# A change to a kernel

A Trainium2 kernel in raw Bass. Each change is traced through the code before it is run; then its result is given, and at the end why.

## The inputs

From the reference program:

~~~python
kernel_name = 'mk_adj_ffn_d1_adj_r2_957d17'
_drawn_inputs = setup_inputs
def setup_inputs(seed: int=0):
    np.random.seed(seed)
    _w = jnp.asarray
    def _rec_inputs():
        import jax
        import jax.numpy as jnp
        _gk = jax.random.key(seed)
        x = -0.0002928 + 1 * jax.random.normal(jax.random.fold_in(_gk, 1), (4096, 256), jnp.float32)
        _a = jax.random.bernoulli(jax.random.fold_in(_gk, 2), 0.000488281, (4096, 4096))
        _a = jnp.logical_or(_a, jnp.swapaxes(_a, -1, -2))
        _a = jnp.logical_or(_a, jnp.eye(4096, dtype=bool))
        _af = _a.astype(jnp.float32)
        _af = _af * jax.random.uniform(jax.random.fold_in(_gk, 3), (4096, 4096), jnp.float32, 0.05, 5.41998)
        adj = _af
        return (x, adj)
    x, adj = _rec_inputs()
    def _L0_gnn_setup():
        import jax, jax.numpy as jnp
        import numpy as np
        N = 4096
        D = 256
        EPS = 1e-12
        key = jax.random.key(seed)
        k1, k2 = jax.random.split(key)
        cur = jax.random.normal(k1, (N, D), dtype=jnp.float32)
        incidence_m = jax.random.normal(k2, (N, N), dtype=jnp.float32)
        return {'cur': cur, 'incidence_m': incidence_m}
    _L0_gnn_all = _L0_gnn_setup()
    _L0_gnn_in = {k: v for k, v in _L0_gnn_all.items() if k in ()}
    del _L0_gnn_all
    def _L0_ffn_setup():
        import jax, jax.numpy as jnp
        import numpy as np
        D_MODEL = 256
        DFF = 1024
        E = 8
        K = 2
        B, N = (2, 1024)
        key = jax.random.key(seed)
        ks = jax.random.split(key, 6)
        x = jax.random.normal(ks[0], (B, N, D_MODEL), dtype=jnp.float32)
        router_w = jax.random.normal(ks[1], (E, D_MODEL), dtype=jnp.float32) * 0.01
        lim1 = float(np.sqrt(6.0 / (D_MODEL + DFF)))
        w1_all = jax.random.uniform(ks[2], (E, DFF, D_MODEL), minval=-lim1, maxval=lim1, dtype=jnp.float32)
        w2_all = jax.random.uniform(ks[3], (E, D_MODEL, DFF), minval=-lim1, maxval=lim1, dtype=jnp.float32)
        b1_all = jax.random.normal(ks[4], (E, DFF), dtype=jnp.float32) * 0.01
        b2_all = jax.random.normal(ks[5], (E, D_MODEL), dtype=jnp.float32) * 0.01
        return {'x': x, 'router_w': router_w, 'w1_all': w1_all, 'b1_all': b1_all, 'w2_all': w2_all, 'b2_all': b2_all}
    _L0_ffn_all = _L0_ffn_setup()
    _L0_ffn_in = {k: v for k, v in _L0_ffn_all.items() if k in ('router_w', 'w1_all', 'b1_all', 'w2_all', 'b2_all')}
    del _L0_ffn_all
    return {'x': x, 'adj': adj, 'L0_ffn_router_w': _L0_ffn_in['router_w'], 'L0_ffn_w1_all': _L0_ffn_in['w1_all'], 'L0_ffn_b1_all': _L0_ffn_in['b1_all'], 'L0_ffn_w2_all': _L0_ffn_in['w2_all'], 'L0_ffn_b2_all': _L0_ffn_in['b2_all']}
def setup_inputs(seed=0):
    import zlib
    import numpy as np
    out = dict(_drawn_inputs(seed))
    spreads = {}
    factors = {'L0_ffn_b1_all': 8.0, 'L0_ffn_b2_all': 8.0}
    for name, (base, spread) in spreads.items():
        noise = np.random.default_rng([zlib.crc32(name.encode()), seed]).standard_normal(out[name].shape)
        drawn = base * np.exp(spread * noise) if base else spread * noise
        out[name] = jnp.asarray(drawn.astype(out[name].dtype))
    for name, factor in factors.items():
        out[name] = (out[name] * factor).astype(out[name].dtype)
    return out
~~~

## The kernel

This version passes the check below. Parts that the changes do not touch are left out, as marked.

~~~python
from contextlib import ExitStack
import concourse.bass as bass
from concourse import mybir
P = 128
F32 = mybir.dt.float32
F16 = mybir.dt.float16
BF16 = mybir.dt.bfloat16
I32 = mybir.dt.int32
ALU = mybir.AluOpType
ACT = mybir.ActivationFunctionType
AX = mybir.AxisListType.X
N, D, DFF, E, K = 4096, 256, 1024, 8, 2
NT = N // P
NPAIR = NT // 2
NQ = NT // 4
UJ = NT // 2
UNIT = UJ * P
DC = D // P
FC = DFF // P
EPS = 1e-5
LNG = 4
LNT = NT // LNG
TT = 256
# ... lines 24 to 36 left out
CUR_UP, ADJ_UP, W_UP, H_UP = 2.0 ** 8, 2.0 ** 4, 2.0 ** 8, 2.0 ** 4
W_LOADED = 2 * 16
CONSTS = 12
SX = 264
def moe_gnn_kernel(nc, x, adj_u, w_all, b1_t, b2_r, rw_t, out):
    with ExitStack() as ctx:
# ... lines 43 to 53 left out
        xall = Wf[:, 0:2 * NT * D].bitcast(F32).rearrange("p (t d) -> p t d", t=NT)
        upper = Wf[:, HE * EW:E * EW]
        adj_sb = upper[:, 0:4 * 2 * UNIT].bitcast(F32).rearrange("p (k n) -> p k n", k=4)
# ... lines 57 to 62 left out
        mu = [parts[2 * b:2 * b + 2] for b in range(4)]
        high = [parts[8 + 2 * b:10 + 2 * b] for b in range(2)]
# ... lines 65 to 67 left out
        R = sb("R", [P, NT * SX + NT * D], F16)
        ch = R[:, 0:NT * SX].rearrange("p (t d) -> p t d", t=NT)
        cl = R[:, NT * SX:].rearrange("p (t d) -> p t d", t=NT)
# ... lines 71 to 82 left out
        assert at <= NT * (SX + D)
# ... lines 84 to 96 left out
        mask_sums = sb("mask_sums", [P, 2, SX])
# ... lines 98 to 105 left out
        stats = sb("stats", [P, NT, 6])
        mv = sb("mv", [P, NT, 2])
        rstd = sb("rstd", [P, NT])
        shift = sb("shift", [P, NT])
        var = sb("var", [P, NT])
        root = sb("root", [P, NT])
        newton = sb("newton", [P, NT])
        cnt = sb("cnt", [P, 2])
# ... lines 114 to 153 left out
        ti = sb("ti", [1, TILES])
        past, pj = (a[0:1, 0:(TILES - EARLY) * E].rearrange("p (t e) -> p t e", e=E) for a in (
            num[:, :, :].rearrange("p u d -> p (u d)"), mask_sums[:, :, :].rearrange("p u d -> p (u d)")))
        te = sb("te", [1, TILES])
        tr = sb("tr", [1, TILES])
        tile_expert = sb("tile_expert", [1, TILES], I32)
        tile_row = sb("tile_row", [1, TILES], I32)
        listed = sb("listed", [P, TILES, SUB, 2], I32)
        mark = sb("mark", [P, HE])
        tok = [sb(f"tok{b}", [P, SUB], I32) for b in range(2)]
        dest = [sb(f"dest{b}", [P, SUB], I32) for b in range(2)]
        gate = [sb(f"gate{b}", [P, SUB]) for b in range(2)]
# ... lines 166 to 171 stand in the diff
        early_xT = PS[:, 7, :].bitcast(F16)
        logits = PS[:, 6, 0:4 * E].rearrange("p (u e) -> p u e", u=4)
        rank = PS[:, 6, 4 * E:8 * E]
        rank_u = rank.rearrange("p (u e) -> p u e", u=4)
        total = PS[:, 6, 8 * E:9 * E]
        h1 = [PS[:, q, :] for q in range(4)]
        yp = [PS[:, 4, :], PS[:, 5, :]]
        last_yp = [PS[:, 4, :], PS[:, 6, :]]
        xT = [PS[:, 6, :].bitcast(F16), PS[:, 7, :].bitcast(F16)]
        adj_in = [sem(f"adj_in{k}") for k in range(4)]
        x_all_in = [sem(f"x_all_in{g}") for g in range(LNG)]
        x_in = sem("x_in")
# ... lines 184 to 195 left out
        stats_ready = sem("stats_ready")
        ln_ready = [sem(f"ln_ready{g}") for g in range(LNG)]
        ch_ready = sem("ch_ready")
        cl_ready = sem("cl_ready")
        high_ready = sem("high_ready")
        positive_ready = sem("positive_ready")
        mask_ready = sem("mask_ready")
        low_ready = sem("low_ready")
        scaled_ready = sem("scaled_ready")
        u_ready = sem("u_ready")
        mask_done = sem("mask_done")
        low_done = sem("low_done")
        acc_done = sem("acc_done")
        cnt_ready = sem("cnt_ready")
        cnt_log_ready = sem("cnt_log_ready")
        cnt_root_ready = sem("cnt_root_ready")
        diag_ready = sem("diag_ready")
        spread_ready = sem("spread_ready")
        scale_row_ready = sem("scale_row_ready")
        hscale_ready = sem("hscale_ready")
        mask_sums_ready = sem("mask_sums_ready")
# ... lines 217 to 219 left out
        x_var_ready = sem("x_var_ready")
        x_log_ready = sem("x_log_ready")
        x_root_ready = sem("x_root_ready")
# ... lines 223 to 249 left out
        def wait(eng, s, value):
            if isinstance(value, int) and value <= 0:
                return
            eng.wait_ge(s, value)
        def waits_apart(eng, *pairs):
            pairs = [(s, v if isinstance(v, int) else eng.to_reg(v)) for s, v in pairs]
            if not all(isinstance(v, int) for _, v in pairs):
# ... lines 257 to 259 left out
        def split_parts(c):
            v, half = c % 2, c // 2 % 2
            if c >= HE * NCH:
                return stage_h[:, v, :], stage_l[:, v, :]
            return tuple(W_mats[:, 2 * (c // NCH) + half, h, v * CH:(v + 1) * CH] for h in range(2))
        def chunks_of(t):
            return [t] if t < 4 else [4, 5] if t == 4 else [t + 1] if t < NT - 1 else []
        block = ctx.enter_context(nc.Block())
        @block.sync
        def _(sp):
            def load_unit(n):
                sp.dma_start(adj_sb[:, n % 4, :], adj_u[n // 4, n % 4]).then_inc(adj_in[n % 4], 16)
            def load_x(p):
                u = 2 * (p % 2)
                sp.dma_start(x1t[:, u:u + 2, :], x[2 * p * P:2 * (p + 1) * P, :].rearrange("(u p) d -> p u d", u=2)
                             ).then_inc(x_in, 16)
            def load_w(c):
                sp.dma_start(stage[:, c % 2, :], w_all[:, c * CH:(c + 1) * CH]).then_inc(wchunk_in[c % 2], 16)
            def store_rows(p):
                u = 2 * (p % 2)
                rows = slice(2 * p * P, 2 * (p + 1) * P)
                sp.wait_ge(rows_low_ready, p + 1)
                sp.dma_start(xn_rows[rows, :].rearrange("(u p) d -> p u d", u=2),
                             xnt_hl[:, :, :]).then_inc(rows_out, 16)
                sp.dma_start(out[rows, :].rearrange("(u p) d -> p u d", u=2),
                             x1t[:, u:u + 2, :]).then_inc(rows_out, 16)
            x_v = x.rearrange("(t p) d -> p t d", p=P)
            for g in range(LNG):
                sp.dma_start(xall[:, g * LNT:(g + 1) * LNT, :],
                             x_v[:, g * LNT:(g + 1) * LNT, :]).then_inc(x_all_in[g], 16)
# ... lines 290 to 292 left out
            sp.dma_start(rw[:, :, :], rw_t).then_inc(small_in, 16)
            sp.dma_start(b1[:, :], b1_t).then_inc(small_in, 16)
            sp.dma_start(b2[:, :, :], b2_r.to_broadcast([P, E, D])).then_inc(small_in, 16)
            load_x(0)
            sp.wait_ge(x_in, 16)
# ... lines 298 to 300 left out
            sp.wait_ge(pads_ready, 3)
            for s in range(SUB):
                rows = slice(N + s * P, N + (s + 1) * P)
                sp.dma_start(out[rows, :], zero).then_inc(pads_out, 16)
                sp.dma_start(xn_rows[rows, :], zero.bitcast(F16)).then_inc(pads_out, 16)
            def store_split(c):
                to = w_split.rearrange("p e (m h n) -> p (e m) h n", m=2, h=2)
                i, v = c // 2 - 2 * HE, c % 2
                for h, part in enumerate((stage_h, stage_l)):
                    sp.dma_start(to[:, i, h, v * CH:(v + 1) * CH], part[:, v, :]).then_inc(wsplit_out[v], 16)
            def load_expert(e):
                for v in range(2):
                    sp.wait_ge(wsplit_out[v], 32 * (NCH // 2) * (e - HE + 1))
                if e >= 4:
                    sp.wait_ge(w_in[e % 2], W_LOADED * (e // 2 + e % 2))
                for half in range(2):
                    part = slice(half * EW // 2, (half + 1) * EW // 2)
                    sp.dma_start(W[:, e, part], w_split[:, e - HE, part]).then_inc(w_in[e % 2], 16)
            def load_list(m, b):
                j = 2 * m + b
                row = sp.value_load(tile_row[0:1, bass.ds(j, 1)], min_val=0, max_val=ROWS - TT)
                wait(sp, listed_in[b], 16 * m)
                sp.dma_start(listed[:, bass.ds(j, 1), :, :].rearrange("p a s w -> p (a s w)"),
                             table[bass.ds(row, TT), :].rearrange("(p s) w -> p (s w)", s=SUB)
                             ).then_inc(listed_in[b], 16)
            for t in range(NT):
                for h in range(2):
                    if t < NT - 2:
                        sp.wait_ge(low_ready, 2 * t + h + 1)
                        load_unit(2 * t + h + 4)
                if t % 2 and t >= 3:
                    p = (t - 3) // 2
                    store_rows(p)
                    if p + 2 < NPAIR:
                        sp.wait_ge(rows_out, 32 * (p + 1))
                        load_x(p + 2)
                for c in chunks_of(t):
                    sp.wait_ge(wlow_ready, c + 1)
                    if c >= HE * NCH:
                        store_split(c)
                    if c + 2 < NT:
                        load_w(c + 2)
                if t == NT - 2:
                    sp.wait_ge(tiles_ready, 2)
                    sp.wait_ge(table_put, 16 * (8 * EQ + 1))
                    for j in range(EARLY):
                        load_list(j // 2, j % 2)
            for b in range(2):
                sp.wait_ge(w_in[b], W_LOADED * (b + 1))
            sp.wait_ge(low_ready, 2 * NT)
# ... lines 351 to 357 stand in the diff
            sp.wait_ge(tiles_ready, 4)
            sp.wait_ge(table_put, 16 * (8 * NQ + 1))
            with sp.Fori(EARLY // 2, LAST) as m:
                load_list(m, 0)
                load_list(m, 1)
            load_list(LAST, 0)
            sp.wait_ge(y_put, 16 * SUB * TILES)
        @block.gpsimd
        def _(pool):
            pool.memset(ident[:, :], 0.0).then_inc(consts, 1)
            pool.memset(tri[:, :], 1.0).then_inc(consts, 1)
            pool.memset(ones[:, :], 1.0).then_inc(consts, 1)
            pool.memset(ch[:, :, D:D + 2], CUR_UP).then_inc(consts, 1)
# ... lines 371 to 373 left out
            pool.affine_select(out=tri[:, :], in_=tri[:, :], compare_op=ALU.is_gt, fill=0.0,
# ... lines 375 to 400 left out
            def gather(m, b):
                j = 2 * m + b
                waits_apart(pool, (tok_ready, j + 1), (xt_ready, j - 1))
                if isinstance(j, int) and j < 2:
                    pool.wait_ge(rows_out, 32 * 2 * EQ)
                    pool.wait_ge(wsplit_out[b], 32 * (E - HE) * NCH // 2)
                if isinstance(j, int) and j == EARLY:
                    pool.wait_ge(rows_out, 32 * NPAIR)
                    pool.wait_ge(pads_out, 16 * 2 * SUB)
                early = isinstance(j, int) and j < EARLY
# ... lines 411 to 414 left out
            def put(m, b):
                j = 2 * m + b
                waits_apart(pool, (y_ready, j + 1))
                for s in range(SUB):
                    if isinstance(m, int) and m == LAST:
# ... lines 420 to 436 left out
            scatter(EQ + 1)
            gather(2, 1)
            put(0, 1)
            step(3)
            with pool.Fori(4, LAST) as m:
                step(m)
            put(LAST - 2, 0)
            gather(LAST, 0)
            put(LAST - 2, 1)
            put(LAST - 1, 0)
            put(LAST - 1, 1)
            put(LAST, 0)
# ... lines 449 to 468 stand in the diff
                act.wait_ge(adj_in[n % 4], 16 * (n // 4 + 1))
# ... lines 470 to 502 stand in the diff
                if c < HE * NCH:
                    act.wait_ge(cl_ready, LNG)
                elif c >= HE * NCH + 2:
                    act.wait_ge(wsplit_out[c % 2], 32 * ((c - HE * NCH) // 2))
                act.activation(split_parts(c)[0], stage[:, c % 2, :], ACT.Copy, scale=W_UP).then_inc(whigh_ready, 1)
            def var_root(p):
                act.wait_ge(var_ready, p + 1)
                act.activation(root2[:, :], var2[:, :], ACT.Ln).then_inc(var_log_ready, 1)
                act.wait_ge(var_log_ready, p + 1)
                act.activation(root2[:, :], root2[:, :], ACT.Exp, scale=-0.5).then_inc(var_root_ready, 1)
            def rows_high(p):
                act.wait_ge(xn_ready, p + 1)
                wait(act, rows_out, 32 * p)
                act.activation(xnt_hl[:, :, 0:D], xnt[:, :, :], ACT.Copy, scale=CUR_UP).then_inc(rows_high_ready, 1)
            def copy_turned(p):
                act.wait_ge(turn_ready, p + 1)
                wait(act, logits_ready, p)
                act.activation(xnT[:, :], turned, ACT.Copy).then_inc(xnT_ready, 1)
            def exps(q):
# ... lines 522 to 545 stand in the diff
                    exps((t - 6) // 4)
# ... lines 547 to 552 stand in the diff
                if t + 1 < NT:
                    positive(t + 1, 1)
                if t % 2 and t >= 3:
                    copy_turned((t - 3) // 2)
                scale_mask_sums(t)
                if t + 1 < NT:
                    make_mask(t + 1, 1)
                if t % 2 == 0 and t >= 2:
                    var_root((t - 2) // 2)
                for c in chunks_of(t):
                    weight_high(c)
            def hidden(m, b):
                j = 2 * m + b
                e = act.value_load(tile_expert[0:1, bass.ds(j, 1)], min_val=0, max_val=E - 1)
                for q in range(4):
                    wait(act, h1_ready, 4 * j + q + 1)
                    wait(act, hl_ready, 4 * j + q - 3)
                    for f in range(2 * q, 2 * q + 2):
                        ins = act.activation(h32[:, f * TT:(f + 1) * TT],
                                             h1[q][:, (f % 2) * TT:(f % 2 + 1) * TT], ACT.Relu,
                                             scale=H_UP / (W_UP * CUR_UP), bias=b1[:, bass.ds(e * FC + f, 1)])
                    ins.then_inc(relu_ready, 1)
            def x_parts(m, b):
# ... lines 576 to 578 left out
                act.activation(xs[b], early_xT if isinstance(j, int) and j < EARLY else xT[b],
                               ACT.Copy).then_inc(xs_ready, 1)
            act.wait_ge(small_in, 48)
            act.activation(b1[:, :], b1[:, :], ACT.Copy, scale=H_UP).then_inc(b1_ready, 1)
# ... lines 583 to 609 left out
        def _(dve):
            steps = [0]
            def count_step(ins):
                steps[0] += 1
                ins.then_inc(dve_step, 1)
            def then(ins):
                count_step(ins)
# ... lines 617 to 621 left out
            dve.tensor_scalar(pads[:, :, 0], pads[:, :, 0], TT - 1, N, ALU.bitwise_and,
                              ALU.bitwise_or).then_inc(pads_ready, 1)
            dve.memset(pads[:, :, 1], 0).then_inc(pads_ready, 1)
            for b in range(2):
                count_step(dve.memset(scan[b][:, 0:4], 0.0))
            count_step(dve.memset(until[:, 0:4], float(EARLY)))
            count_step(dve.memset(taken[:, E:E + 1], 0.0))
            then(dve.tensor_copy(count[:, :], base[:, :]))
            def newton_step(y, v, a, y0, scale=1.0):
                then(dve.scalar_tensor_tensor(a, y0, -0.5 * scale, y0, ALU.mult, ALU.mult))
                then(dve.tensor_tensor(a, a, v, ALU.mult))
                return dve.scalar_tensor_tensor(y, a, 1.5, y0, ALU.add, ALU.mult)
            def group_stats(g):
# ... lines 635 to 648 stand in the diff
                                         ALU.mult).then_inc(stats_ready, 1)
            def make_low(t, h):
                n = 2 * t + h
                dve.wait_ge(high_ready, n + 1)
                wait(dve, low_done, t - 1)
                if t < 2:
# ... lines 655 to 676 stand in the diff
                w_high, w_low = split_parts(c)
                dve.scalar_tensor_tensor(w_low, stage[:, c % 2, :], W_UP, w_high, ALU.mult,
                                         ALU.subtract).then_inc(wlow_ready, 1)
            def residual(t):
                b, p = t % 2, t // 2
                dve.wait_ge(acc_done, t + 1)
                dve.wait_ge(mask_sums_ready, t + 1)
                if t == 0:
                    dve.wait_ge(pads_out, 16 * 2 * SUB)
                dve.tensor_tensor(num[:, b, 0:D + 1], acc[b][:, 0:D + 1], mask_sums[:, b, 0:D + 1],
                                  ALU.add).then_inc(num_ready, 1)
                dve.wait_ge(num_ready, t + 1)
                then(dve.reciprocal(rec[:, b:b + 1], num[:, b, D:D + 1]))
                dve.wait_ge(x_in, 16 * (p + 1))
                then(dve.scalar_tensor_tensor(x1t[:, t % 4, :], num[:, b, 0:D], rec[:, b:b + 1],
                                              x1t[:, t % 4, :], ALU.mult, ALU.add))
                count_step(dve.bn_stats(st2[:, b, :], x1t[:, t % 4, :]))
# ... lines 694 to 699 left out
            def norm_rows(p):
# ... lines 701 to 704 left out
                for u in range(2):
                    ins = dve.tensor_scalar(xnt[:, u, :], x1t[:, 2 * (p % 2) + u, :], mv2[:, u, 0:1],
                                            rs2[:, u:u + 1], ALU.subtract, ALU.mult)
                ins.then_inc(xn_ready, 1)
            def rows_low(p):
                dve.wait_ge(rows_high_ready, p + 1)
                dve.scalar_tensor_tensor(xnt_hl[:, :, D:2 * D], xnt[:, :, :], CUR_UP, xnt_hl[:, :, 0:D],
# ... lines 712 to 741 left out
            def list_places(q):
                dve.wait_ge(rank_ready, q + 1)
                then(dve.tensor_tensor(pos[:, :, :], rank_u, count[:, :].unsqueeze(1).to_broadcast([P, 4, E]),
                                       ALU.add))
                then(dve.tensor_tensor(count[:, :], count[:, :], total, ALU.add))
                then(dve.tensor_tensor(place[:, :, :, :], oh[:, :, :, :],
                                       pos[:, :, :].unsqueeze(1).to_broadcast([P, 2, 4, E]), ALU.mult))
                dve.wait_ge(table_put, 128 * q + 16)
                dve.tensor_copy(entry_gate, gates[:, :, :])
                then(dve.tensor_scalar(entry[:, :, :, 0], entry[:, :, :, 0], 4 * P, None, ALU.add))
                with nc.allow_low_precision(reason="row numbers are whole and below 2^24"):
                    dve.tensor_reduce(slots[:, :, :], place[:, :, :, :], AX, ALU.add).then_inc(slots_ready, 1)
# ... lines 754 to 762 stand in the diff
                ins.then_inc(ln_ready[g], 1)
            ends = scan[1][:, 4:4 + E]
            def run_ends():
                a, b = scan
                then(dve.tensor_tensor(b[:, 4:4 + E], a[:, 4:4 + E], a[:, 3:3 + E], ALU.add))
                then(dve.tensor_tensor(a[:, 4:4 + E], b[:, 4:4 + E], b[:, 2:2 + E], ALU.add))
                then(dve.tensor_tensor(b[:, 4:4 + E], a[:, 4:4 + E], a[:, 0:E], ALU.add))
            def find_tiles(tiles, n, past, pj, rows):
                def row_b(a):
                    return a.unsqueeze(1).to_broadcast([1, n, E])
                then(dve.tensor_tensor(past, ti[:, tiles].unsqueeze(2).to_broadcast([1, n, E]),
                                       row_b(ends[0:1, :]), ALU.is_ge))
                then(dve.tensor_tensor(pj, past, row_b(jump[0:1, :]), ALU.mult))
                then(dve.tensor_reduce(te[:, tiles], past, AX, ALU.add))
                then(dve.tensor_reduce(tr[:, tiles], pj, AX, ALU.add))
                dve.tensor_scalar(tile_expert[:, tiles], te[:, tiles], float(E - 1), None, ALU.min
                                  ).then_inc(tiles_ready, 1)
                dve.tensor_tensor(tile_row[:, tiles], rows[:, tiles], tr[:, tiles], ALU.add).then_inc(tiles_ready, 1)
            def early_tiles():
# ... lines 782 to 791 left out
                find_tiles(slice(0, EARLY), EARLY, early_past[:, :, :], early_jump[:, :, :], row0)
                dve.wait_ge(tiles_ready, 2)
                then(dve.tensor_scalar(row0[:, :], ti[:, :], taken[0:1, 0:1], float(TT), ALU.add, ALU.mult))
            def late_tiles():
# ... lines 796 to 802 left out
                find_tiles(slice(EARLY, TILES), TILES - EARLY, past, pj, row0)
# ... lines 804 to 809 left out
            def h_parts(m, b):
                j = 2 * m + b
                wait(dve, yp_ready, j - 1)
                for q in range(4):
                    s = slice(q * 512, (q + 1) * 512)
# ... lines 815 to 818 left out
            def outputs(m, b, banks=None):
# ... lines 820 to 837 left out
                bank = early_yp if isinstance(j, int) and j < EARLY else yp[b]
                dve.scalar_tensor_tensor(y32[b], bank.rearrange("p (s d) -> p s d", s=SUB),
                                         1 / (H_UP * W_UP), b2[:, bass.ds(e, 1), :].to_broadcast([P, SUB, D]),
                                         ALU.mult, ALU.add).then_inc(y_step, 1)
                dve.wait_ge(y_step, 2 * (j + 1))
                for s in range(SUB):
                    ins = dve.tensor_scalar(y_out[b][:, s, :], y32[b][:, s, :], gate[b][:, s:s + 1], None, ALU.mult)
                ins.then_inc(y_ready, 1)
            def step(m, b, more_tokens=True):
                if more_tokens:
                    tokens(m + 1, b)
                h_parts(m, b)
# ... lines 850 to 872 stand in the diff
                    first_choice((t - 6) // 4)
                if t % 4 == 3 and t >= 7:
                    second_choice((t - 7) // 4)
# ... lines 876 to 883 stand in the diff
                    add_mask(t, h)
                for h in range(2):
                    add_high(t, h)
                if t % 2 == 0 and t >= 2:
                    norm_rows((t - 2) // 2)
                if t % 4 == 1 and t >= 5:
                    less_max((t - 5) // 4)
                for c in chunks_of(t):
                    weight_low(c)
                if t == NT - 3:
                    early_tiles()
                if t == NT - 1:
                    tokens(0, 0)
                    tokens(0, 1)
            residual(NT - 1)
# ... lines 899 to 926 left out
                step(m, 1)
            step(LAST - 1, 0)
            step(LAST - 1, 1, more_tokens=False)
            step(LAST, 0, more_tokens=False)
            outputs(LAST, 0, banks=last_yp)
        @block.tensor
        def _(pe):
            warm_in = ch[:, 0:2, 0:D]
            def warm(count):
                for _ in range(count):
                    pe.matmul(turned, ident16[:, :], warm_in, start=True, stop=True)
            pe.wait_ge(consts, CONSTS)
# ... lines 939 to 953 stand in the diff
                wait(pe, high_ready, 2 * t + h + 1)
                if h == 0:
                    wait(pe, num_ready, t - 1)
                for jj in range(UJ):
                    jt = h * UJ + jj
                    pe.matmul(o, high[r % 2][h][:, jj * P:(jj + 1) * P], ch[:, jt, 0:D + 1],
                              start=(jt == 0), stop=False)
            def low_pass(q, r, h):
                t, o = 4 * q + r, acc[r % 2][:, 0:D + 1]
                wait(pe, low_ready, 2 * t + h + 1)
                for jj in range(UJ):
                    ins = pe.matmul(o, low[r % 2][h][:, jj * P:(jj + 1) * P], ch[:, h * UJ + jj, 0:D + 1],
                                    start=False, stop=False)
                if h == 1:
                    ins.then_inc(low_done, 1)
# ... lines 969 to 984 stand in the diff
                wait(pe, xnT_ready, pair)
                for u in range(2):
                    for c in range(DC):
                        s = slice(c * P, (c + 1) * P)
                        ins = pe.transpose(turned[:, u * D + c * P:u * D + (c + 1) * P], xnt[:, u, s],
                                           ident[:, :])
                ins.then_inc(turn_ready, 1)
            def router(pair, at, quad):
                wait(pe, xnT_ready, pair + 1)
                if at == 0:
                    wait(pe, z_ready, quad)
                if isinstance(pair, int) and pair == 0:
                    pe.wait_ge(small_in, 48)
                for u in range(2):
                    for c in range(DC):
                        ins = pe.matmul(logits[:, 2 * at + u, :], xnT[:, u * D + c * P:u * D + (c + 1) * P],
                                        rw[:, c, :], start=(c == 0), stop=(c == DC - 1))
                ins.then_inc(logits_ready, 1)
            def ranks(quad):
                wait(pe, sel_ready, quad + 1)
                sel_f = sel[:, :, :].rearrange("p u e -> p (u e)")
                pe.matmul(rank, tri[:, :], sel_f, start=True, stop=False)
                for d in range(1, 4):
                    pe.matmul(rank[:, d * E:4 * E], ones[:, :], sel_f[:, 0:(4 - d) * E], start=False, stop=(d == 3))
                for u in range(4):
                    ins = pe.matmul(total, ones[:, :], sel[:, u, :], start=(u == 0), stop=(u == 3))
                ins.then_inc(rank_ready, 1)
            def period(q, r):
                first = isinstance(q, int) and q == 0
                if first and r == 0:
                    for h in range(2):
                        pe.wait_ge(ch_ready, 2 * h + 2)
# ... lines 1017 to 1030 stand in the diff
                if r == 3:
                    turn(2 * q)
                high_pass(q, r, 0)
                spread_scales(q, r)
                high_pass(q, r, 1)
                if r == 1 and not first:
                    router(2 * q - 1, 1, q - 1)
                if r == 3:
                    router(2 * q, 0, q)
                low_pass(q, r, 0)
                low_pass(q, r, 1)
            def body(q):
                for r in range(4):
# ... lines 1044 to 1051 left out
            def hidden(m, b, between=None):
# ... lines 1053 to 1057 left out
                for q in range(4):
                    if isinstance(j, int) and j == 0:
                        pe.wait_ge(*((num_ready, NT - 1 + q) if q < 2 else (mask_sums_ready, NT - 3 + q)))
# ... lines 1061 to 1063 left out
                    for f in range(2 * q, 2 * q + 2):
                        o = h1[q][:, (f % 2) * TT:(f % 2 + 1) * TT]
                        for c in range(DC):
# ... lines 1067 to 1071 left out
                            ins = pe.matmul(o, w1l, x_high, start=False, stop=(c == DC - 1))
                    ins.then_inc(h1_ready, 1)
            def x_turn(m, b):
                j = 2 * m + b
                wait(pe, xg_in[b], 16 * SUB * (m + 1))
                early = isinstance(j, int) and j < EARLY
                bank = early_xT if early else xT[b]
                wait(pe, xs_ready, j if early else j - 1)
                for h in range(2):
                    for s in range(SUB):
                        for c in range(DC):
                            at = h * DC * TT + c * TT + s * P
                            ins = pe.transpose(bank[:, at:at + P],
                                               xg[b][:, s, h * D + c * P:h * D + (c + 1) * P], ident16[:, :])
                ins.then_inc(xt_ready, 1)
            def second(m, b, banks=None):
                j = 2 * m + b
                e = pe.value_load(tile_expert[0:1, bass.ds(j, 1)], min_val=0, max_val=E - 1)
                early = isinstance(j, int) and j < EARLY
                bank = early_yp if early else yp[b]
                wait(pe, y_ready, j if early else j - 1)
                for s in range(SUB):
                    for f in range(FC):
                        if s == 0 and f % 2 == 0:
                            wait(pe, hl_ready, 4 * j + f // 2 + 1)
                        fs = slice(f * TT + s * P, f * TT + (s + 1) * P)
# ... lines 1098 to 1101 left out
                        ins = pe.matmul(o, hh[b][:, fs], w2l, start=False, stop=(f == FC - 1))
                    if banks or s == SUB - 1:
                        ins.then_inc(yp_ready, 1)
            def step(m, b, more=True):
# ... lines 1106 to 1108 left out
                if not (isinstance(m, int) and 2 * m + b == 0):
# ... lines 1110 to 1132 left out
def kernel(x, adj, L0_ffn_router_w, L0_ffn_w1_all, L0_ffn_b1_all, L0_ffn_w2_all, L0_ffn_b2_all):
# ... lines 1134 to 1138 left out
    adj_u = c(a(adj).reshape(NPAIR, 2, P, 2, UJ, P).transpose(0, 1, 3, 5, 4, 2)).reshape(NPAIR, 4, P, UNIT)
# ... lines 1140 to 1156 left out
~~~

## The check

Each version is built for the chip and then run in the instruction-level simulator with its race detector on. The run must end, and the outputs must be finite and agree with the reference within bounds. A version can fail by a data race, a semaphore race, a deadlock, NaN or inf, wrong values, a read of memory that it has not written, or a refusal by the build. The simulator fills memory that was never written with NaN and refuses most reads of bytes that still belong to an earlier tile.

## Change 1, to the kernel above

~~~diff
--- before.py
+++ after.py
@@ -166,6 +166,7 @@
         PS = ctx.enter_context(nc.psum_tensor("PS", [P, 8, 512], F32))
         acc = [PS[:, u, :] for u in range(2)]
         macc = [PS[:, 2 + u, :] for u in range(2)]
+        macc0 = PS[:, 7, :]
         turned = PS[:, 4, :]
         spread = PS[:, 5, 0:P]
         early_yp = PS[:, 5, :]
@@ -351,7 +352,7 @@
             load_expert(HE)
             load_expert(HE + 1)
             sp.wait_ge(acc_done, NT)
-            sp.wait_ge(u_ready, 2 * NT)
+            sp.wait_ge(u_ready, 2 * (NT - 1))
             for e in range(HE + 2, E):
                 load_expert(e)
             store_rows(NPAIR - 1)
@@ -449,20 +450,21 @@
         @block.scalar
         def _(act):
             def norm(g):
-                act.wait_ge(stats_ready, g // 2 + 1)
                 for t in range(g * LNT, (g + 1) * LNT):
                     ins = act.activation(xall[:, t, :], xall[:, t, :], ACT.Identity, bias=shift[:, t:t + 1],
                                          scale=rstd[:, t:t + 1])
                 ins.then_inc(ln_ready[g], 1)
             def cur_high(g):
-                act.wait_ge(ln_ready[g], 1)
-                sl = slice(g * LNT, (g + 1) * LNT)
-                act.activation(ch[:, sl, 0:D], xall[:, sl, :], ACT.Copy).then_inc(ch_ready, 1)
-            def x_root(half):
-                tiles = slice(2 * half * LNT, 2 * (half + 1) * LNT)
-                act.wait_ge(x_var_ready, half + 1)
+                act.wait_ge(stats_ready, g + 1)
+                for t in range(g * LNT, (g + 1) * LNT):
+                    ins = act.activation(ch[:, t, 0:D], xall[:, t, :], ACT.Identity, bias=shift[:, t:t + 1],
+                                         scale=rstd[:, t:t + 1])
+                ins.then_inc(ch_ready, 1)
+            def x_root(g):
+                tiles = slice(g * LNT, (g + 1) * LNT)
+                act.wait_ge(x_var_ready, g + 1)
                 act.activation(root[:, tiles], var[:, tiles], ACT.Ln).then_inc(x_log_ready, 1)
-                act.wait_ge(x_log_ready, half + 1)
+                act.wait_ge(x_log_ready, g + 1)
                 act.activation(root[:, tiles], root[:, tiles], ACT.Exp, scale=-0.5).then_inc(x_root_ready, 1)
             def positive(t, h):
                 n = 2 * t + h
@@ -470,33 +472,38 @@
                 wait(act, acc_done, t - 3)
                 act.activation(mu[t % 4][h].bitcast(BF16), adj_sb[:, n % 4, :], ACT.Relu).then_inc(positive_ready, 1)
             def make_mask(t, h):
-                act.wait_ge(positive_ready, 2 * t + h + 1)
+                act.wait_ge(positive_ready, 2 * (t - 2) + h + 1)
                 act.activation(mu[t % 4][h], mu[t % 4][h].bitcast(BF16), ACT.Sign).then_inc(mask_ready, 1)
             def make_high(t, h):
                 n = 2 * t + h
                 act.wait_ge(adj_in[n % 4], 16 * (n // 4 + 1))
                 wait(act, low_done, t - 1)
-                wait(act, u_ready, 2 * (t - 1))
+                if t == 2:
+                    act.wait_ge(acc_done, 1)
+                wait(act, u_ready, 2 * (t - 2))
                 act.activation(high[t % 2][h], adj_sb[:, n % 4, :], ACT.Copy, scale=ADJ_UP).then_inc(high_ready, 1)
             def count_root(t):
                 b = slice(t % 2, t % 2 + 1)
-                act.wait_ge(cnt_ready, t + 1)
+                n = t + 1 if t > 1 else 2 - t
+                act.wait_ge(cnt_ready, n)
                 act.activation(cnt_root[:, b], cnt[:, b], ACT.Ln, scale=1 / (CUR_UP * ADJ_UP ** 2)
                                ).then_inc(cnt_log_ready, 1)
-                act.wait_ge(cnt_log_ready, t + 1)
+                act.wait_ge(cnt_log_ready, n)
                 act.activation(cnt_root[:, b], cnt_root[:, b], ACT.Exp, scale=-0.5).then_inc(cnt_root_ready, 1)
-                act.wait_ge(cnt_root_ready, t + 1)
-                wait(act, spread_ready, t)
+            def make_diag(t):
+                b = slice(t % 2, t % 2 + 1)
+                act.wait_ge(cnt_root_ready, t + 1 if t > 1 else 1)
+                wait(act, spread_ready, t - 1)
                 act.activation(diag[:, :], ident16[:, :], ACT.Identity, scale=cnt_root[:, b]).then_inc(diag_ready, 1)
             def copy_spread(t):
-                act.wait_ge(spread_ready, t + 1)
-                wait(act, scaled_ready, 2 * t)
+                act.wait_ge(spread_ready, t)
+                wait(act, scaled_ready, 2 * (t - 1))
                 act.activation(scale_row[:, :], spread, ACT.Copy).then_inc(scale_row_ready, 1)
             def scale_mask_sums(t):
                 b = t % 2
-                act.wait_ge(hscale_ready, t + 1)
+                act.wait_ge(hscale_ready, max(t + 1, 2))
                 wait(act, num_ready, t - 1)
-                act.activation(mask_sums[:, b, 0:D + 1], macc[b][:, 0:D + 1], ACT.Identity,
+                act.activation(mask_sums[:, b, 0:D + 1], (macc[b] if t else macc0)[:, 0:D + 1], ACT.Identity,
                                scale=hscale[:, b:b + 1]).then_inc(mask_sums_ready, 1)
             def weight_high(c):
                 act.wait_ge(wchunk_in[c % 2], 16 * (c // 2 + 1))
@@ -522,24 +529,35 @@
                 act.wait_ge(z_ready, q + 1)
                 act.activation(ez[:, :, :], z[:, :, :], ACT.Exp).then_inc(exp_ready, 1)
             act.preload_act_table_set("natural_log_exp_and_others")
-            positive(0, 0)
-            make_mask(0, 0)
+            x_root(0)
+            cur_high(0)
             make_high(0, 0)
-            x_root(0)
-            norm(0)
-            cur_high(0)
+            x_root(1)
             cur_high(1)
-            positive(0, 1)
-            make_mask(0, 1)
+            x_root(2)
             make_high(0, 1)
-            x_root(1)
+            cur_high(2)
+            x_root(3)
+            cur_high(3)
+            make_high(1, 0)
+            make_high(1, 1)
             norm(2)
-            cur_high(2)
-            cur_high(3)
-            for t in range(NT):
-                if t > 0:
-                    make_high(t, 0)
-                    make_high(t, 1)
+            count_root(1)
+            make_diag(1)
+            norm(3)
+            positive(2, 0)
+            copy_spread(1)
+            make_mask(2, 0)
+            positive(2, 1)
+            make_mask(2, 1)
+            count_root(0)
+            scale_mask_sums(0)
+            scale_mask_sums(1)
+            weight_high(0)
+            weight_high(1)
+            for t in range(2, NT):
+                make_high(t, 0)
+                make_high(t, 1)
                 if t % 2 and t >= 3:
                     rows_high((t - 3) // 2)
                 if t % 4 == 2 and t >= 6:
@@ -547,6 +565,7 @@
                 if t + 1 < NT:
                     positive(t + 1, 0)
                 count_root(t)
+                make_diag(t)
                 if t + 1 < NT:
                     make_mask(t + 1, 0)
                 copy_spread(t)
@@ -635,14 +654,14 @@
                 dve.wait_ge(x_all_in[g], 16)
                 for t in range(g * LNT, (g + 1) * LNT):
                     count_step(dve.bn_stats(stats[:, t, :], xall[:, t, :]))
-            def group_scales(half):
-                tiles = slice(2 * half * LNT, 2 * (half + 1) * LNT)
+            def group_scales(g):
+                tiles = slice(g * LNT, (g + 1) * LNT)
                 after()
                 for t in range(tiles.start, tiles.stop):
                     count_step(dve.bn_aggr(mv[:, t, :], stats[:, t, :]))
                 after()
                 dve.tensor_scalar(var[:, tiles], mv[:, tiles, 1], EPS, None, ALU.add).then_inc(x_var_ready, 1)
-                dve.wait_ge(x_root_ready, half + 1)
+                dve.wait_ge(x_root_ready, g + 1)
                 then(newton_step(rstd[:, tiles], var[:, tiles], newton[:, tiles], root[:, tiles]))
                 then(dve.tensor_scalar(rstd[:, tiles], rstd[:, tiles], CUR_UP, None, ALU.mult))
                 dve.scalar_tensor_tensor(shift[:, tiles], mv[:, tiles, 0], -1.0, rstd[:, tiles], ALU.mult,
@@ -655,22 +674,26 @@
                     dve.wait_ge(table_put, 16)
                 dve.scalar_tensor_tensor(low[t % 2][h], adj_sb[:, n % 4, :], ADJ_UP, high[t % 2][h], ALU.mult,
                                          ALU.subtract).then_inc(low_ready, 1)
+            def make_mask(t, h):
+                n = 2 * t + h
+                dve.wait_ge(adj_in[n % 4], 16)
+                dve.tensor_scalar(mu[t][h], adj_sb[:, n % 4, :], 0.0, None, ALU.is_gt).then_inc(mask_ready, 1)
             def counts(t):
                 b = t % 2
-                dve.wait_ge(mask_done, t + 1)
-                dve.tensor_scalar(cnt[:, b:b + 1], macc[b][:, D:D + 1], CUR_UP, None, ALU.max).then_inc(cnt_ready, 1)
+                dve.wait_ge(mask_done, t + 1 if t > 1 else 2 - t)
+                dve.tensor_scalar(cnt[:, b:b + 1], (macc[b] if t else macc0)[:, D:D + 1], CUR_UP, None, ALU.max).then_inc(cnt_ready, 1)
             def head_scale(t):
                 b = slice(t % 2, t % 2 + 1)
-                dve.wait_ge(cnt_root_ready, t + 1)
+                dve.wait_ge(cnt_root_ready, t + 1 if t > 1 else 2 - t)
                 newton_step(hscale[:, b], cnt[:, b], cnt_newton[:, b], cnt_root[:, b],
                             1 / (CUR_UP * ADJ_UP ** 2)).then_inc(hscale_ready, 1)
             def add_mask(t, h):
                 m = mu[t % 4][h].rearrange("p (j i) -> p j i", j=UJ)
-                dve.wait_ge(scale_row_ready, t + 1)
+                dve.wait_ge(scale_row_ready, t)
                 dve.tensor_tensor(m, m, scale_row[:, :].unsqueeze(1).to_broadcast([P, UJ, P]), ALU.mult
                                   ).then_inc(scaled_ready, 1)
             def add_high(t, h):
-                dve.wait_ge(scaled_ready, 2 * t + h + 1)
+                dve.wait_ge(scaled_ready, 2 * (t - 1) + h + 1)
                 dve.tensor_tensor(mu[t % 4][h], mu[t % 4][h], high[t % 2][h], ALU.add).then_inc(u_ready, 1)
             def weight_low(c):
                 dve.wait_ge(whigh_ready, c + 1)
@@ -754,9 +777,11 @@
             def cur_low(g):
                 sl = slice(g * LNT, (g + 1) * LNT)
                 dve.wait_ge(ch_ready, g + 1)
+                dve.wait_ge(ln_ready[g], 1)
                 dve.tensor_tensor(cl[:, sl, :], xall[:, sl, :], ch[:, sl, 0:D], ALU.subtract).then_inc(cl_ready, 1)
             def norm(g):
-                dve.wait_ge(stats_ready, g // 2 + 1)
+                dve.wait_ge(stats_ready, g + 1)
+                dve.wait_ge(ch_ready, g + 1)
                 for t in range(g * LNT, (g + 1) * LNT):
                     ins = dve.tensor_scalar(xall[:, t, :], xall[:, t, :], rstd[:, t:t + 1], shift[:, t:t + 1],
                                             ALU.mult, ALU.add)
@@ -850,23 +875,42 @@
                 if not (isinstance(m, int) and 2 * m + b == 0):
                     outputs(*((m - 1, 1) if b == 0 else (m, 0)))
             group_stats(0)
+            group_scales(0)
             group_stats(1)
-            group_scales(0)
-            norm(1)
+            group_scales(1)
+            make_mask(0, 0)
             make_low(0, 0)
             group_stats(2)
+            group_scales(2)
             group_stats(3)
-            group_scales(1)
-            norm(3)
+            group_scales(3)
+            make_mask(0, 1)
             make_low(0, 1)
-            for g in range(LNG):
-                cur_low(g)
-            for t in range(NT):
-                if t > 0:
-                    make_low(t, 0)
+            make_mask(1, 0)
+            make_low(1, 0)
+            make_mask(1, 1)
+            make_low(1, 1)
+            norm(0)
+            cur_low(0)
+            counts(1)
+            norm(1)
+            cur_low(1)
+            head_scale(1)
+            cur_low(2)
+            cur_low(3)
+            for h in range(2):
+                add_mask(1, h)
+            for h in range(2):
+                add_high(1, h)
+            counts(0)
+            head_scale(0)
+            residual(0)
+            weight_low(0)
+            weight_low(1)
+            for t in range(2, NT):
+                make_low(t, 0)
                 counts(t)
-                if t > 0:
-                    make_low(t, 1)
+                make_low(t, 1)
                 if t % 2 and t >= 3:
                     rows_low((t - 3) // 2)
                 if t % 4 == 2 and t >= 6:
@@ -876,8 +920,7 @@
                 if t % 4 == 0 and t >= 8:
                     list_places((t - 8) // 4)
                 head_scale(t)
-                if t > 0:
-                    residual(t - 1)
+                residual(t - 1)
                 if t % 2 == 0 and t >= 2:
                     variances((t - 2) // 2)
                 for h in range(2):
@@ -939,15 +982,16 @@
             pe.wait_ge(ch_ready, 1)
             warm(12)
             def mask_pass(q, r, h):
-                t, o = 4 * q + r, macc[r % 2][:, 0:D + 1]
+                first = isinstance(q, int) and q == 0 and r == 0
+                t, o = 4 * q + r, (macc0 if first else macc[r % 2])[:, 0:D + 1]
                 wait(pe, mask_ready, 2 * t + h + 1)
                 if h == 0:
-                    wait(pe, mask_sums_ready, t - 1)
+                    wait(pe, mask_sums_ready, t - 1 if not (isinstance(t, int) and t == 2) else 0)
                 for jj in range(UJ):
                     jt = h * UJ + jj
                     ins = pe.matmul(o, mu[r][h][:, jj * P:(jj + 1) * P], ch[:, jt, 0:D + 1],
-                                    start=(jt == 0), stop=(jt == NT - 1))
-                if h == 1:
+                                    start=(jt == 0), stop=(jt == NT - 1 and not first))
+                if h == 1 and not first:
                     ins.then_inc(mask_done, 1)
             def high_pass(q, r, h):
                 t, o = 4 * q + r, acc[r % 2][:, 0:D + 1]
@@ -969,16 +1013,26 @@
             def u_pass(q, r):
                 t, o = 4 * q + r, acc[r % 2][:, 0:D]
                 for h in range(2):
-                    wait(pe, u_ready, 2 * t + h + 1)
+                    wait(pe, u_ready, 2 * (t - 1) + h + 1)
                     for jj in range(UJ):
                         jt = h * UJ + jj
                         ins = pe.matmul(o, mu[r][h][:, jj * P:(jj + 1) * P], cl[:, jt, :],
                                         start=False, stop=(jt == NT - 1))
                 ins.then_inc(acc_done, 1)
+            def cur_low_passes():
+                for jt in range(NT):
+                    if jt % LNT == 0:
+                        pe.wait_ge(cl_ready, jt // LNT + 1)
+                    h, jj = divmod(jt, UJ)
+                    s = slice(jj * P, (jj + 1) * P)
+                    a = pe.matmul(acc[0][:, 0:D], high[0][h][:, s], cl[:, jt, :], start=False, stop=(jt == NT - 1))
+                    m = pe.matmul(macc0[:, 0:D], mu[0][h][:, s], cl[:, jt, :], start=False, stop=(jt == NT - 1))
+                a.then_inc(acc_done, 1)
+                m.then_inc(mask_done, 1)
             def spread_scales(q, r):
                 t = 4 * q + r
-                wait(pe, diag_ready, t + 1)
-                wait(pe, scale_row_ready, t)
+                wait(pe, diag_ready, t)
+                wait(pe, scale_row_ready, t - 1)
                 pe.matmul(spread, ones[:, :], diag[:, :], start=True, stop=True).then_inc(spread_ready, 1)
             def turn(pair):
                 wait(pe, xn_ready, pair + 1)
@@ -1017,14 +1071,21 @@
                         mask_pass(0, 0, h)
                         high_pass(0, 0, h)
                         low_pass(0, 0, h)
-                    spread_scales(0, 0)
+                    return
+                if first and r == 1:
+                    for h in range(2):
+                        mask_pass(0, 1, h)
+                    for h in range(2):
+                        high_pass(0, 1, h)
+                    for h in range(2):
+                        low_pass(0, 1, h)
+                    spread_scales(0, 1)
+                    cur_low_passes()
                     return
                 mask_pass(q, r, 0)
                 mask_pass(q, r, 1)
                 if r == 0 and not (isinstance(q, int) and q < 2):
                     ranks(q - 2)
-                if first and r == 1:
-                    pe.wait_ge(cl_ready, LNG)
                 u_pass(*((q - 1, 3) if r == 0 else (q, r - 1)))
                 if r == 1 and not first:
                     turn(2 * q - 1)
~~~

### Trace

**Step 1, the hunks.**
- PSUM: `macc0` is a new name for bank 7.
- SP: the `u_ready` target drops to 2*(NT-1).
- ACT helpers: `cur_high` now normalises raw `xall` straight into `ch`. `x_root` runs per group. `make_mask`, `make_high`, `count_root`, `make_diag`, `copy_spread` and `scale_mask_sums` get new counts.
- ACT order: a prologue handles tiles 0 and 1, and the loop starts at 2.
- DVE helpers: `group_scales` runs per group, `make_mask` is new for tiles 0 and 1, and counts shift in `counts`, `head_scale`, `add_mask`, `add_high`. `cur_low` and `norm` gain waits.
- DVE order: a prologue, and the loop from 2.
- PE: `mask_pass`, `u_pass` and `spread_scales` are shifted. `cur_low_passes` is new. `period` has a new r == 1 branch.

**Step 2, algebra of tile 0.** The other tiles accumulate (mask*scale_row + high)·cl into `acc`. Tile 0 puts high·cl in `acc[0]` and mask·cl in `macc0`, and `scale_mask_sums(0)` multiplies `macc0` by `hscale`. The sum in `residual(0)` is the same quantity. Column D of `macc0` is outside `macc0[:, 0:D]`, so the count is kept.

**Step 3, accumulation groups.** Bank 7 gets start at jt 0 of `mask_pass(0,0,0)` and none later. Bank 0 gets start at `high_pass(0,0,0)`. Tile 1 uses banks 1 and 3, and spread uses bank 5. The Trainium skill's PSUM page says a starting matmul clears bits only in its own bank and quadrants. Nothing between touches banks 0 or 7, so the cl matmuls add. 257 columns fit one bank.

**Step 4, layer norm prologue.** Can x_root and group_scales lock? DVE `group_scales(0)` raises x_var to 1 and waits for root 1, and ACT starts with `x_root(0)`. ACT `cur_high(0)` needs stats 1, then `make_high(0,0)`, then `x_root(1)`. DVE scales(1) gets root 2, then `make_low(0,0)` needs high 1, already issued. Scales(2) needs root 3, after `cur_high(1)` with stats 2. ACT `cur_high(2)` needs stats 3, and `x_root(3)` feeds scales(3). Then ACT makes high 3 and 4 with low_done target 0, and DVE makes low 2, 3, 4. No cycle.

In-place writes of `xall`: DVE `norm(g)` waits `ch_ready, g + 1`, so ACT has read the raw group. ACT's `norm(2)` and `norm(3)` follow its own `cur_high` with a covering wait between (`x_log_ready` 4 in `x_root(3)`, `cnt_log_ready` 1 in `count_root(1)`), and the stats reads lie behind `stats_ready`. `cur_low` waits `ln_ready[g]`, which covers both writers. ACT fuses its affine while DVE rounds twice for groups 0 and 1. The difference lands in `cl`, at fp32 rounding size.

**Step 5, DVE mask.** Input is fp32 SBUF, output is the fp16 view `mu[t][h]`, operation `is_gt` gives 1.0 or 0.0; legal. Inputs are non-negative, so it equals Relu then Sign. `adj_in[n % 4]` at 16 is the first unit. Unit n+4 waits `low_ready` n+1, and the mask read precedes `make_low` on the in-order DVE.

**Step 6, mask_ready has two incrementing engines.** Could ACT's increment for tile 2 stand in for DVE's fourth? ACT reaches `make_mask(2,0)` after `count_root(1)`, which waits cnt_ready 1. `counts(1)` waits mask_done 1, and PE raises that after waiting mask_ready 4. The increments are ordered.

**Step 7, tile 1 and then tile 0.** PE r = 0 waits ch 2 and 4, masks 1 and 2, high and low 1 and 2. At r = 1 it takes masks 3 and 4, mask_done becomes 1, then high and low 3 and 4, low_done 2. `counts(1)` waits 2-1 = 1, and `count_root(1)` waits cnt 1. `make_diag(1)` gives diag 1, spread_scales(0,1) waits 1 and gives spread 1.

`cur_low_passes` waits cl 1 to 4. DVE reaches `cur_low(3)` after `head_scale(1)` (root 1, present) and after ACT `norm(3)`, which follows `make_diag(1)`. ACT's `positive(2,0)` needs unit 4, released by low_ready 1 before SP's wlow wait; unit 5 likewise. Then mask_done is 2, `counts(0)` waits 2, cnt is 2, root is 2, hscale is 2. Both `scale_mask_sums` wait for 2. `residual(0)` has acc_done 1 and mask_sums 1. Weights 0 and 1 follow behind cl_ready 4, so `xall` is dead, and SP then moves on to units 6 and 7.

**Step 8, buffer reuse.** `acc_done` is attached to `a`, while `m`, reading `mu[0]`, comes after it. Can `positive(4,0)` overwrite `mu[0]` early? It waits acc_done 1 only, but ACT earlier passed `count_root(0)`, which needs mask_done 2, attached to `m`. Closed there.

`high[0]` for tile 2 waits low_done 1 and `acc_done, 1`, and `a` is the last reader. `high[1]` for tile 3 waits u_ready 2, both halves of add_high(1). `add_mask(1)` writes `mu[1]` after `counts(1)` saw mask_done 1, so `mask_pass(0,1)` has finished reading.

**Step 9, first loop trip, t = 2.** mask_pass waits 5 and 6, made in the ACT prologue. `macc[0]` was never used before, so the zero target is sound. `u_pass(0,1)` waits u 1 and 2. high_pass waits num 1. `counts(2)` waits mask_done 3, and root waits are 3. Spread waits diag 2 and scale_row 1. `copy_spread(2)` waits spread 2 and scaled 2. `add_mask(2)` waits scale_row 2, and `add_high(2,0)` waits scaled 3. All are exact. At t = 3, `macc[1]` waits mask_sums 2, which includes tile 1.

**Step 10, middle and end.** For t = 16, u_pass waits 31 and 32, after fifteen earlier tiles gave 30. `make_high(16)` waits u 28, meaning tiles 1 to 14. For t = 31 the totals are u 62, acc_done 32, mask_done 32 and num 32; SP's target is 62. A target of 64 would never be met.

**Step 11, small state.** `cnt[0]` is rewritten by `counts(2)` after `head_scale(0)` saw root 2. `hscale[0]` is rewritten after root 3, which ACT gives after `scale_mask_sums(0)`. `cnt_root[0]` is rewritten after cnt 3, behind `head_scale(0)` on DVE. Bank 7 is reused by `early_xT` late. PE waited mask_sums 2 at tile 3, and `counts(0)` lies behind that chain, so no bank conflict.

**Step 12, left out.** The layout of `parts` and any left-out waits on the shifted semaphores are not printed, so nothing is concluded from them.

**Step 13, weighing.** No printed count, order or operand fails. The riskiest access is `positive(4,0)` over `mu[0]` against the last `m` matmul, closed by `count_root(0)` waiting cnt_ready 2 behind mask_done 2. The forecast is a pass, with the left-out lines as the remaining doubt.

Verdict before the run: it passes the check (chance of passing: 86 in 100).

### Result

The version passed the check. It also gave the right result on a Trainium2 chip.

## Why change 1 passed

A near version deadlocked:

~~~text
DeadlockException: Deadlock detected!
simulate(): machine quiescent with 50 timeline(s) still parked — deadlock:
  core 0 I-1139: parked on SemWait { wait: SyncWait { sync_type: semaphore, id: 134, ant_name: Some("positive_ready"), wait_mode: sem_ge_imm, wait_value: Some(5), wait_reg: None }, receive_overhead_ns: 8 }
  core 0 I-3283: parked on SemWait { wait: SyncWait { sync_type: semaphore, id: 144, ant_name: Some("cnt_root_ready"), wait_mode: sem_ge_imm, wait_value: Some(2), wait_reg: None }, receive_overhead_ns: 7 }
[cut]
~~~

From that version to this one:

~~~diff
--- before.py
+++ after.py
@@ -473,5 +473,5 @@
                 act.activation(mu[t % 4][h].bitcast(BF16), adj_sb[:, n % 4, :], ACT.Relu).then_inc(positive_ready, 1)
             def make_mask(t, h):
-                act.wait_ge(positive_ready, 2 * t + h + 1)
+                act.wait_ge(positive_ready, 2 * (t - 2) + h + 1)
                 act.activation(mu[t % 4][h], mu[t % 4][h].bitcast(BF16), ACT.Sign).then_inc(mask_ready, 1)
             def make_high(t, h):
~~~

`make_mask` on ACT is now called only for tiles 2 to 31, since DVE's own `make_mask` builds tiles 0 and 1. `positive` likewise starts at `positive(2, 0)`, so `positive_ready` has no increments from the first two tiles. The line that keeps this right is `act.wait_ge(positive_ready, 2 * (t - 2) + h + 1)`. `make_mask(2, 0)` waits for 1, which `positive(2, 0)` gives. `make_mask(31, 1)` waits for 60, the total of thirty tiles.

The near version kept `2 * t + h + 1`, so `make_mask(2, 0)` asked for 5. Only one increment had been issued on ACT, and the later `positive` calls stand behind the wait on that in-order queue. The message shows `I-1139` parked on `positive_ready` at 5. `I-3283`, parked on `cnt_root_ready` at 2, is likely DVE's `head_scale(0)`: its increment comes from `count_root(0)`, which ACT issues after `make_mask(2, 0)`.

The deciding rule comes from the code: a wait's target must not exceed the increments that can be issued before it. The Trainium skill's TensorE page supplies that ScalarE's queue is strict FIFO.

The trace in hindsight. Steps 7 to 10 came closest to deciding it, recounting the shifted chains: 62 for `u_ready`, and 32 each for `acc_done` and `mask_done`. The `positive_ready` wait, which the near run shows was the fragile one, was never counted. Step 6 takes up `make_mask(2,0)` only for `mask_ready`, and step 13's "No printed count, order or operand fails" covers a count not worked out. The run settles step 12's doubt about left-out waits for this version; the layout of `parts` stays unprinted.

To carry over. When the first trips of a producer move to another engine, recount every semaphore that producer and its feeder increment, including the private one between two helpers on one in-order queue, at the first remaining call and the last.
